# A change to a kernel

A Trainium2 kernel in raw Bass. Each change is traced through the code before it is run; then its result is given, and at the end why.

## The inputs

From the reference program:

~~~python
kernel_name = 'mk_macaron_d1_jaxref_r8_86c20f'
_drawn_inputs = setup_inputs
def setup_inputs(seed: int=0):
    np.random.seed(seed)
    _w = jnp.asarray
    def _L0_attn_setup():
        import jax, jax.numpy as jnp
        import numpy as np
        H = 512
        D = H // 4
        key = jax.random.key(seed)
        k1, k2, k3, k4, k5 = jax.random.split(key, 5)
        x = jax.random.normal(k1, (4, 512, H), dtype=jnp.float32)
        s_in = 1.0 / np.sqrt(H)
        Wqkv = jax.random.normal(k2, (H, 3 * D), dtype=jnp.float32) * s_in
        bqkv = jax.random.normal(k3, (3 * D,), dtype=jnp.float32) * 0.01
        Wo = jax.random.normal(k4, (D, H), dtype=jnp.float32) * (1.0 / np.sqrt(D))
        bo = jax.random.normal(k5, (H,), dtype=jnp.float32) * 0.01
        return {'x': x, 'Wqkv': Wqkv, 'bqkv': bqkv, 'Wo': Wo, 'bo': bo}
    _L0_attn_in = _L0_attn_setup()
    def _L0_ffn_setup():
        import jax, jax.numpy as jnp
        import numpy as np
        DIM = 512
        INTER = 128
        E = 16
        GROUPS = 4
        LIM = 2
        K = 2
        SHARED_INTER = 2 * INTER
        SCALE = 1.0
        key = jax.random.key(seed)
        ks = jax.random.split(key, 16)
        def n(k, shape, s=0.02):
            return jax.random.normal(k, shape, jnp.float32) * s
        return {'x': jax.random.normal(ks[0], (1, 256, DIM), jnp.float32), 'router_w': n(ks[1], (DIM, E)), 'router_b': n(ks[2], (E,)), 'router_bias': n(ks[3], (E,), 1.0), 'ew1': n(ks[4], (E, DIM, INTER)), 'eb1': n(ks[5], (E, INTER)), 'ew2': n(ks[6], (E, DIM, INTER)), 'eb2': n(ks[7], (E, INTER)), 'ew3': n(ks[8], (E, INTER, DIM)), 'eb3': n(ks[9], (E, DIM)), 'sw1': n(ks[10], (DIM, SHARED_INTER)), 'sb1': n(ks[11], (SHARED_INTER,)), 'sw2': n(ks[12], (DIM, SHARED_INTER)), 'sb2': n(ks[13], (SHARED_INTER,)), 'sw3': n(ks[14], (SHARED_INTER, DIM)), 'sb3': n(ks[15], (DIM,))}
    _L0_ffn_in = _L0_ffn_setup()
    _d = {'L0_attn_x': _L0_attn_in['x'], 'L0_attn_Wqkv': _L0_attn_in['Wqkv'], 'L0_attn_bqkv': _L0_attn_in['bqkv'], 'L0_attn_Wo': _L0_attn_in['Wo'], 'L0_attn_bo': _L0_attn_in['bo'], 'L0_ffn_router_w': _L0_ffn_in['router_w'], 'L0_ffn_router_b': _L0_ffn_in['router_b'], 'L0_ffn_router_bias': _L0_ffn_in['router_bias'], 'L0_ffn_ew1': _L0_ffn_in['ew1'], 'L0_ffn_eb1': _L0_ffn_in['eb1'], 'L0_ffn_ew2': _L0_ffn_in['ew2'], 'L0_ffn_eb2': _L0_ffn_in['eb2'], 'L0_ffn_ew3': _L0_ffn_in['ew3'], 'L0_ffn_eb3': _L0_ffn_in['eb3'], 'L0_ffn_sw1': _L0_ffn_in['sw1'], 'L0_ffn_sb1': _L0_ffn_in['sb1'], 'L0_ffn_sw2': _L0_ffn_in['sw2'], 'L0_ffn_sb2': _L0_ffn_in['sb2'], 'L0_ffn_sw3': _L0_ffn_in['sw3'], 'L0_ffn_sb3': _L0_ffn_in['sb3']}
    _x0 = _d['L0_attn_x']
    _d['L0_attn_x'] = jax.random.normal(jax.random.fold_in(jax.random.key(seed), 1), (4, 512, 512), dtype=_x0.dtype)
    del _x0
    return _d
def setup_inputs(seed=0):
    import zlib
    import numpy as np
    out = dict(_drawn_inputs(seed))
    spreads = {}
    factors = {'L0_attn_bqkv': 5.206,
     'L0_attn_bo': 5.815,
     'L0_ffn_router_w': 8.0,
     'L0_ffn_router_b': 198.504,
     'L0_ffn_eb1': 8.0,
     'L0_ffn_eb2': 8.0,
     'L0_ffn_sb1': 33.4,
     'L0_ffn_sb2': 32.104}
    for name, (base, spread) in spreads.items():
        noise = np.random.default_rng([zlib.crc32(name.encode()), seed]).standard_normal(out[name].shape)
        drawn = base * np.exp(spread * noise) if base else spread * noise
        out[name] = jnp.asarray(drawn.astype(out[name].dtype))
    for name, factor in factors.items():
        out[name] = (out[name] * factor).astype(out[name].dtype)
    return out
~~~

## The kernel

This version passes the check below. Parts that the changes do not touch are left out, as marked.

~~~python
import concourse.bass as bass
from concourse import mybir
from contextlib import ExitStack
P = 128
D = 512
KC = D // P
T = 2048
NT = T // P
G = 4
GT = NT // G
GW = GT * P
E = 16
EG = 4
TOPK = 2
FI = 128
SI = 256
SF = SI // P
HD = 128
EPS = 1e-5
SCALE = float(HD) ** -0.5
NB = (TOPK * T + E * (P - 1)) // P
NBP = NB + 1
LOW = -3.0e38
OUTSIDE = 1 << 20
C_ID, C_R, C_B = 0, 128, 256
C_REV16 = C_B + NBP
C_REV4 = C_REV16 + 16
C_THR = C_REV4 + 4
C_TK = C_THR + 16
C_P = C_TK + 32
C_EMOD = C_P + 1
C_MASK = C_EMOD + 1
C_SB1 = C_MASK + 3
C_SB2 = C_SB1 + 2
C_BQKV = C_SB2 + 2
C_RB = C_BQKV + 3
C_RBIAS = C_RB + 16
NKEEP = C_RBIAS + 16
S_TRI, S_SELS, S_SELO, S_SELV, S_B12, S_B3 = 0, 128, 256, 384, 512, 768
NONCE = 768 + 512
def macaron_kernel(nc, x_in, keep_in, once_in, rw_in, w12_in, w3_in, sw12_in, sw3_in, wqkv_in, wo_in, out):
    F32, BF16, I32, U32 = mybir.dt.float32, mybir.dt.bfloat16, mybir.dt.int32, mybir.dt.uint32
    ALU, ACT, AX = mybir.AluOpType, mybir.ActivationFunctionType, mybir.AxisListType
    with ExitStack() as ctx:
        def sb(name, shape, dt=F32):
            return ctx.enter_context(nc.sbuf_tensor(name, shape, dt))
        def sem(name):
            return ctx.enter_context(nc.semaphore(name))
        bank = [ctx.enter_context(nc.psum_tensor(f"bank{i}", [P, 512], F32)) for i in range(8)]
# ... lines 50 to 63 left out
        eoh = sb("eoh", [P, NBP], BF16)
        gates = sb("gates", [P, TOPK, NT])
        eid = sb("eid", [1, NBP], I32)
        gidx = sb("gidx", [P, NBP], U32)
# ... lines 68 to 74 left out
        mhalf = sb("mhalf", [P, GT])
        slot_f = sb("slot_f", [P, TOPK * NT])
        slot_i = sb("slot_i", [P, TOPK * NT], I32)
        r_i = sb("r_i", [P, TOPK * NT], I32)
        b_i = sb("b_i", [P, TOPK * NT], I32)
        r_f = sb("r_f", [P, TOPK * NT])
        b_f = sb("b_f", [P, TOPK * NT])
        nmax = sb("nmax", [P, GT])
        rsum = sb("rsum", [P, GT])
        rinv = sb("rinv", [P, GT])
        s16 = sb("s16", [P, 16 * 6])
        xn = sb("xn", [P, 2, D])
        xT = sb("xT", [P, 3, KC, GW])
        shared = sb("shared", [P, 4 * 512])
        work = sb("work", [P, 5888])
        sh_h = shared[:, 0:1024].rearrange("p (f n) -> p f n", f=SF)
        sh_u = shared[:, 1024:1536]
        yin = shared[:, :].rearrange("p (s k n) -> p s k n", s=2, k=2)
        wqkv = work[:, 0:1536].rearrange("p (c n) -> p c n", c=KC)
        wo = work[:, 1536:2048]
# ... lines 95 to 109 left out
        xn_d = [nc.dram_tensor(f"xn_d{l}", [T, D], F32) for l in range(2)]
        y_d = [nc.dram_tensor(f"y_d{l}", [TOPK * T, D], F32) for l in range(2)]
        keep_in_s, once_s, rw_s, x_s = sem("keep_loaded"), sem("once_loaded"), sem("rw_loaded"), [sem(f"x_loaded{g}") for g in range(G)]
        sw12_s, sw3_s, w12_s, w3_s = sem("sw12_loaded"), sem("sw3_loaded"), sem("w12_loaded"), sem("w3_loaded")
        attw_s = sem("attn_weights_loaded")
        consts_s = sem("consts_ready")
        mhalf_s = sem("mhalf_ready")
        vstep = sem("vector_step")
        var_s = sem("variance_ready")
        rstd_s = sem("rstd_ready")
        xn_s = sem("xn_ready")
        xn_out = [sem("xn_stored0"), sem("xn_stored1")]
        tr_s = sem("transposed")
        trc_s = sem("transposed_copied")
        logit_s = sem("logits_done")
        gu_s = sem("shared_gate_up_done")
        shact_s = sem("shared_act_done")
        shmul_s = sem("shared_mul_done")
        z_s = sem("shared_out_done")
        zc_s = sem("shared_out_copied")
        zadd_s = sem("shared_added")
        lb_s = sem("router_exp_in")
        ex_s = sem("router_exp_done")
        chosen_s = sem("chosen_ready")
        prefix_s = sem("prefix_done")
        onehot_s = sem("onehots_ready")
        table_s = sem("table_done")
        index_s = sem("indices_ready")
        gi_s, si_s = sem("gather_index"), sem("scatter_index")
        got_s = [sem("gathered0"), sem("gathered1")]
        put_s = [sem("scattered0"), sem("scattered1")]
        gT_s, gTc_s = sem("block_transposed"), sem("block_transposed_copied")
        egu_s, esilu_s, eh_s = sem("block_gate_up"), sem("block_silu"), sem("block_h")
        ehT_s, ehTc_s = sem("block_h_transposed"), sem("block_h_transposed_copied")
        ed_s, yo_s = sem("block_down"), sem("block_out_ready")
        yin_s = [sem("results_loaded0"), sem("results_loaded1")]
        ysc_s = sem("results_scaled")
        ysc2_s = sem("results_summed")
        comb_s = sem("combined")
        qkv_s, qkvc_s = sem("qkv_done"), sem("qkv_copied")
        sc_s, nmax_s, exp_s, prob_s = sem("scores_done"), sem("row_max_ready"), sem("exp_done"), sem("probs_ready")
        pv_s, pvc_s, o_s, att_s = sem("pv_done"), sem("pv_copied"), sem("attn_out_done"), sem("attn_added")
        out_s = sem("out_stored")
        LN_ORDER = [("f0", 0), ("f0", 1), ("f0", 2), ("f0", 3), ("a", 0), ("a", 1), ("f1", 0), ("a", 2), ("f1", 1),
                    ("a", 3), ("f1", 2), ("f1", 3)]
        LN_AT = {key: GT * n for n, key in enumerate(LN_ORDER)}
        TR_ORDER = [("f0", 0), ("f0", 1), ("f0", 2), ("f0", 3), ("a", 0), ("a", 1), ("p", 0), ("f1", 0), ("a", 2), ("p", 1),
                    ("f1", 1), ("a", 3), ("p", 2), ("f1", 2), ("p", 3), ("f1", 3)]
        TR_AT = {key: GT * n for n, key in enumerate(TR_ORDER)}
        def stores_before(kind, g, i):
            n = 0
            for key in LN_ORDER:
                for j in range(GT):
                    if key == (kind, g) and j == i:
                        return n
                    if key[0] != "a" and j % 2 == i % 2:
                        n += 1
        XT_SLOT = {("f0", g): g % 3 for g in range(G)} | {("a", g): 2 for g in range(G)} | {("f1", g): g % 3 for g in range(G)}
        SH = lambda l, g: l * G + g
        block = ctx.enter_context(nc.Block())
        @block.sync
        def _(sp):
            def store_xn(l, g):
                for i in range(GT):
                    j = LN_AT[f"f{l}", g] + i
                    t = g * GT + i
                    sp.wait_ge(xn_s, j + 1)
                    sp.dma_start(xn_d[l][t * P:(t + 1) * P, :], xn[:, i % 2, :]).then_inc(xn_out[i % 2], 16)
            def load_results(l, g):
                yv = y_d[l].rearrange("(k t p) n -> t p k n", k=TOPK, p=P)
                for i in range(GT):
                    n = l * NT + g * GT + i
                    if n % NT == 0:
                        for s in range(2):
                            sp.wait_ge(put_s[s], 16 * (l + 1) * ((NB + 1 - s) // 2))
                        sp.wait_ge(z_s, GT * G * (l + 1))
                        sp.wait_ge(shmul_s, SF * G * (l + 1))
                    if n % NT >= 2:
                        sp.wait_ge(comb_s, n - 1)
                    sp.dma_start(yin[:, i % 2, :, :], yv[g * GT + i]).then_inc(yin_s[i % 2], 16)
            def store_out(g):
                for t in range(g * GT, (g + 1) * GT):
                    sp.wait_ge(comb_s, NT + t + 1)
                    sp.dma_start(out[t * P:(t + 1) * P, :], x[:, t, :]).then_inc(out_s, 16)
            xv = x_in.rearrange("(t p) n -> p t n", p=P)
            sp.dma_start(x[:, 0:GT, :], xv[:, 0:GT, :]).then_inc(x_s[0], 16)
            sp.dma_start(keep[:, :], keep_in).then_inc(keep_in_s, 16)
            sp.dma_start(rw[:, :, :], rw_in).then_inc(rw_s, 16)
            sp.dma_start(sw12[:, :, :], sw12_in).then_inc(sw12_s, 16)
            sp.dma_start(x[:, GT:2 * GT, :], xv[:, GT:2 * GT, :]).then_inc(x_s[1], 16)
            sp.dma_start(work[:, 0:NONCE], once_in).then_inc(once_s, 16)
            sp.dma_start(sw3[:, :, :], sw3_in).then_inc(sw3_s, 16)
            for g in range(2, G):
                sp.dma_start(x[:, g * GT:(g + 1) * GT, :], xv[:, g * GT:(g + 1) * GT, :]).then_inc(x_s[g], 16)
            store_xn(0, 0)
            for g in range(1, G):
                store_xn(0, g)
            sp.wait_ge(index_s, 1)
            sp.dma_start(wqkv, wqkv_in).then_inc(attw_s, 16)
            sp.dma_start(wo, wo_in).then_inc(attw_s, 16)
            load_results(0, 0)
            load_results(0, 1)
            load_results(0, 2)
            store_xn(1, 0)
            load_results(0, 3)
            store_xn(1, 1)
            store_xn(1, 2)
            store_xn(1, 3)
            for g in range(G):
                load_results(1, g)
                if g:
                    store_out(g - 1)
            store_out(G - 1)
            sp.wait_ge(out_s, 16 * NT)
        @block.gpsimd
        def _(pool):
            def rsqrt(n):
                pool.wait_ge(var_s, n + 1)
                pool.tensor_tensor(rstd[:, :], veps[:, :], mhalf[:, :], ALU.pow).then_inc(rstd_s, 1)
            def shared_part(l, g):
                u = SH(l, g)
                for f in range(SF):
                    pool.wait_ge(shact_s, u * 2 * SF + 2 * f + 2)
                    pool.tensor_tensor(sh_h[:, f, :], sh_h[:, f, :], sh_u, ALU.mult).then_inc(shmul_s, 1)
                for i in range(GT):
                    t = g * GT + i
                    pool.wait_ge(zc_s, u * GT + i + 1)
                    pool.tensor_tensor(x[:, t, :], x[:, t, :], sh_z[:, i % 2, :], ALU.add).then_inc(zadd_s, 1)
            def combine(l, g):
                for i in range(GT):
                    t = g * GT + i
                    n = l * NT + t
                    pool.wait_ge(yin_s[i % 2], 16 * (n // 2 + 1))
                    if n % NT == 0:
                        pool.wait_ge(zadd_s, GT * G * (l + 1))
                    for k in range(TOPK):
                        pool.tensor_scalar(yin[:, i % 2, k, :], yin[:, i % 2, k, :], gates[:, k, t:t + 1], None,
                                           ALU.mult).then_inc(ysc_s, 1)
                    pool.wait_ge(ysc_s, TOPK * n + 2)
                    pool.tensor_tensor(yin[:, i % 2, 0, :], yin[:, i % 2, 0, :], yin[:, i % 2, 1, :], ALU.add).then_inc(ysc2_s, 1)
                    pool.wait_ge(ysc2_s, n + 1)
                    pool.tensor_tensor(x[:, t, :], x[:, t, :], yin[:, i % 2, 0, :], ALU.add).then_inc(comb_s, 1)
            last_token, last_result = pool.to_reg(T - 1), pool.to_reg(TOPK * T - 1)
            def gather(l, b, q, s):
                pool.tensor_copy(gi[:, s:s + 1], gidx[:, bass.ds(b, 1)]).then_inc(gi_s, 1)
                pool.drain()
                pool.indirect_dma_start(xg[:, s, :], None, xn_d[l][:, :], bass.IndirectOffsetOnAxis(ap=gi[:, s:s + 1], axis=0),
                                        bounds_check=last_token, oob_is_err=False).then_inc(got_s[s], 16)
            def scatter(l, b, s):
                pool.wait_ge(yo_s, l * NB + b + 1)
                pool.tensor_copy(si[:, s:s + 1], sidx[:, bass.ds(b, 1)]).then_inc(si_s, 1)
                pool.drain()
                pool.indirect_dma_start(y_d[l][:, :], bass.IndirectOffsetOnAxis(ap=si[:, s:s + 1], axis=0), yo[:, s, :], None,
                                        bounds_check=last_result, oob_is_err=False).then_inc(put_s[s], 16)
            def experts(l):
                pool.wait_ge(index_s, l + 1)
                for s in range(2):
                    pool.wait_ge(xn_out[s], 16 * (l + 1) * NT // 2)
                gather(l, 0, 0, 0)
                gather(l, 1, 0, 1)
                with pool.Fori(0, NB - 3, 2) as b:
                    for s in range(2):
                        pool.wait_ge(gT_s, b + (l * NB + s + 1))
                        gather(l, b + (s + 2), 0, s)
                        scatter(l, b + s, s)
                for b in range(NB - 3, NB):
                    s = b % 2
                    if b + 2 < NB:
                        pool.wait_ge(gT_s, l * NB + b + 1)
                        gather(l, b + 2, 0, s)
                    scatter(l, b, s)
            pool.memset(mhalf[:, :], -0.5).then_inc(mhalf_s, 1)
            pool.wait_ge(mhalf_s, 1)
            rsqrt(0)
            rsqrt(1)
            shared_part(0, 0)
            rsqrt(2)
            rsqrt(3)
            for g in range(1, G):
                shared_part(0, g)
            experts(0)
            combine(0, 0)
            rsqrt(4)
            combine(0, 1)
            rsqrt(5)
            rsqrt_n = 6
            for g in range(1, G):
                if g + 1 < G:
                    combine(0, g + 1)
                rsqrt(rsqrt_n)
                rsqrt_n += 1
                if g + 1 < G:
                    rsqrt(rsqrt_n)
                    rsqrt_n += 1
            rsqrt(rsqrt_n)
            for g in range(G):
                shared_part(1, g)
            experts(1)
            for g in range(G):
                combine(1, g)
        @block.scalar
        def _(act):
            def copy_T(kind, g, i):
                key = (kind, g)
                k = TR_AT[key] + i
                act.wait_ge(tr_s, k + 1)
                if kind == "p":
                    dst = pT[:, i % 2, :, :]
                else:
                    dst = xT[:, XT_SLOT[key], :, i * P:(i + 1) * P]
                nc.scalar.activation(dst, bank[k % 2][:, :].rearrange("p (c n) -> p c n", c=KC), ACT.Copy).then_inc(trc_s, 1)
            def shared_part(l, g):
                u = SH(l, g)
                for f in range(SF):
                    act.wait_ge(gu_s, u * 2 * SF + 2 * f + 1)
                    if u:
                        act.wait_ge(z_s, u * GT)
                    nc.scalar.activation(sh_h[:, f, :], bank[3][:, :], ACT.Silu, bias=keep[:, C_SB1 + f:C_SB1 + f + 1]).then_inc(shact_s, 1)
                    act.wait_ge(gu_s, u * 2 * SF + 2 * f + 2)
                    if u or f:
                        act.wait_ge(shmul_s, u * SF + f)
                    nc.scalar.activation(sh_u, bank[4][:, :], ACT.Identity, bias=keep[:, C_SB2 + f:C_SB2 + f + 1]).then_inc(shact_s, 1)
                for i in range(GT):
                    n = u * GT + i
                    act.wait_ge(z_s, n + 1)
                    if n >= 2:
                        act.wait_ge(zadd_s, n - 1)
                    nc.scalar.activation(sh_z[:, i % 2, :], bank[6 + i % 2][:, :], ACT.Copy, scale=0.5).then_inc(zc_s, 1)
            def attn_copies(g, n):
                act.wait_ge(qkv_s, 3 * g + n + 1)
                if n < 2:
                    nc.scalar.activation([qT, kT][n], bank[3 + n][:, :], ACT.Identity, bias=keep[:, C_BQKV + n:C_BQKV + n + 1]).then_inc(qkvc_s, 1)
                else:
                    nc.scalar.activation(v, bank[5][:, :].rearrange("p (t n) -> p t n", t=GT), ACT.Copy).then_inc(qkvc_s, 1)
            def exp(g, i):
                act.wait_ge(nmax_s, g * GT + i + 1)
                nc.scalar.activation(prob[:, i % 2, :], bank[3 + i % 2][:, :], ACT.Exp, bias=nmax[:, i:i + 1], scale=SCALE,
                                     accum_out=rsum[:, i:i + 1]).then_inc(exp_s, 1)
            def copy_pv(g, i):
                n = g * GT + i
                act.wait_ge(pv_s, n + 1)
                nc.scalar.activation(oT[:, i % 2, :], bank[6][:, 0:P], ACT.Copy).then_inc(pvc_s, 1)
            def softmax_part(g):
# ... lines 353 to 361 left out
            def router_exp(l):
                act.wait_ge(lb_s, l + 1)
                nc.scalar.activation(work[:, 0:NT * E], work[:, 0:NT * E], ACT.Exp).then_inc(ex_s, 1)
            def block_act(l, b, s):
                q = l * NB + b
                act.wait_ge(egu_s, q + 1)
                nc.scalar.activation(e_silu[:, s, :], bank[3 + s][:, 0:FI], ACT.Silu).then_inc(esilu_s, 1)
            def block_copy_T(l, b, s):
                act.wait_ge(gT_s, b + (l * NB + 1))
                nc.scalar.activation(xgT[:, s, :, :], bank[s][:, :].rearrange("p (c n) -> p c n", c=KC), ACT.Copy).then_inc(gTc_s, 1)
            def experts(l):
                block_copy_T(l, 0, 0)
                with act.Fori(0, NB - 1, 2) as b:
                    for s in range(2):
                        block_act(l, b + s, s)
                        block_copy_T(l, b + (s + 1), 1 - s)
                block_act(l, NB - 1, 0)
            act.wait_ge(keep_in_s, 16)
            for i in range(GT):
                copy_T("f0", 0, i)
            act.dma_start(w12[:, :, :], w12_in).then_inc(w12_s, 16)
            act.dma_start(w3[:, :], w3_in).then_inc(w3_s, 16)
            act.wait_ge(consts_s, 1)
            shared_part(0, 0)
            for g in range(1, G):
                for i in range(GT):
                    copy_T("f0", g, i)
            router_exp(0)
            for g in range(1, G):
# ... lines 391 to 400 left out
            for g in range(1, G):
                last = g == G - 1
                attn_copies(g, 0)
                if not last:
                    copy_T("f1", g - 1, 0)
                    copy_T("f1", g - 1, 1)
                attn_copies(g, 1)
                if not last:
                    copy_T("f1", g - 1, 2)
                    copy_T("f1", g - 1, 3)
                attn_copies(g, 2)
                for i in range(GT):
                    copy_T(*(("f1", g - 1) if last else ("a", g + 1)), i)
                softmax_part(g)
            shared_part(1, 0)
            for i in range(GT):
                copy_T("f1", 3, i)
            router_exp(1)
            for g in range(1, G):
# ... lines 420 to 422 left out
        def _(pe):
            def fill_T(kind, g, i):
                k = TR_AT[kind, g] + i
                pe.wait_ge(xn_s, LN_AT[kind, g] + i + 1)
                if k >= 2:
                    pe.wait_ge(trc_s, k - 1)
                for c in range(KC):
                    ins = pe.transpose(bank[k % 2][:, c * P:(c + 1) * P], xn[:, i % 2, c * P:(c + 1) * P], ident)
                ins.then_inc(tr_s, 1)
            def router(l, g, i):
                key = (f"f{l}", g)
                t = g * GT + i
                pe.wait_ge(trc_s, TR_AT[key] + i + 1)
                for c in range(KC):
                    ins = pe.matmul(bank[2][:, t * E:(t + 1) * E], xT[:, XT_SLOT[key], c, i * P:(i + 1) * P], rw[:, c, :],
                                    start=(c == 0), stop=(c == KC - 1))
                if i == GT - 1:
                    ins.then_inc(logit_s, 1)
            def ffn_tiles(l, g, tiles, flush=False):
                for i in tiles:
                    fill_T(f"f{l}", g, i)
                    if i:
                        router(l, g, i - 1)
                if flush:
                    router(l, g, GT - 1)
            def shared_part(l, g):
                u = SH(l, g)
                src = xT[:, XT_SLOT[f"f{l}", g], :, :]
                for m in range(2 * SF):
                    if u * 2 * SF + m >= 2:
                        pe.wait_ge(shact_s, u * 2 * SF + m - 1)
                    col = (m // 2) * P + (m % 2) * SI
                    for c in range(KC):
                        ins = pe.matmul(bank[3 + m % 2][:, :], sw12[:, c, col:col + P], src[:, c, :], start=(c == 0), stop=(c == KC - 1))
                    ins.then_inc(gu_s, 1)
                pe.wait_ge(shmul_s, (u + 1) * SF)
                for i in range(GT):
                    n = u * GT + i
                    if n >= 2:
                        pe.wait_ge(zc_s, n - 1)
                    if l and g == 0 and i == 1:
                        pe.wait_ge(att_s, NT)
                    o = bank[6 + i % 2][:, :]
                    pe.matmul(o, sel_sb3[:, :], b3[:, :], start=True, stop=False)
                    for f in range(SF):
                        ins = pe.matmul(o, sh_h[:, f, i * P:(i + 1) * P], sw3[:, f, :], start=False, stop=(f == SF - 1))
                    ins.then_inc(z_s, 1)
            def prefix(l):
                chosen = work[:, 4480:4608].bitcast(BF16)
                pe.wait_ge(chosen_s, l + 1)
                pe.matmul(bank[0][:, 0:NT * E], tri[:, :], chosen, start=True, stop=True)
                pe.matmul(bank[1][:, 0:NT * E], ones[:, :], chosen, start=True, stop=True).then_inc(prefix_s, 1)
            def table(l):
                ohr = work[:, 0:2048].bitcast(BF16)
                obv = work[:, 2048:2048 + 48 * 32].bitcast(BF16)
                pe.wait_ge(onehot_s, l + 1)
                for n in range(TOPK * NT):
                    ins = pe.matmul(bank[0][:, 0:2 * NBP], ohr[:, n * P:(n + 1) * P], obv[:, n * 2 * NBP:(n + 1) * 2 * NBP],
                                    start=(n == 0), stop=(n == TOPK * NT - 1))
                ins.then_inc(table_s, 1)
            def qkv(g, n):
# ... lines 484 to 501 left out
            def scores(g, i):
                if i == 0:
                    pe.wait_ge(qkvc_s, 3 * g + 2)
                if i >= 2:
                    pe.wait_ge(exp_s, g * GT + i - 1)
                pe.matmul(bank[3 + i % 2][:, :], qT[:, i * P:(i + 1) * P], kT, start=True, stop=True).then_inc(sc_s, 1)
            def probs_T(g, i):
                k = TR_AT["p", g] + i
                pe.wait_ge(prob_s, g * GT + i + 1)
                pe.wait_ge(trc_s, k - 1)
                for t in range(GT):
                    ins = pe.transpose(bank[k % 2][:, t * P:(t + 1) * P], prob[:, i % 2, t * P:(t + 1) * P], ident)
                ins.then_inc(tr_s, 1)
# ... lines 515 to 523 left out
            def out_proj(g, i):
                n = g * GT + i
                pe.wait_ge(pvc_s, n + 1)
                if n:
                    pe.wait_ge(att_s, n)
                pe.matmul(bank[7][:, :], sel_bo[:, :], b3[:, :], start=True, stop=False)
                pe.matmul(bank[7][:, :], oT[:, i % 2, :], wo, start=False, stop=True).then_inc(o_s, 1)
# ... lines 531 to 543 left out
            def block_T(l, b, s, q16):
                pe.wait_ge(got_s[s], q16)
                pe.wait_ge(gTc_s, b + (l * NB - 1)) if not (l == 0 and isinstance(b, int) and b < 2) else None
                for c in range(KC):
                    ins = pe.transpose(bank[s][:, c * P:(c + 1) * P], xg[:, s, c * P:(c + 1) * P], ident)
                ins.then_inc(gT_s, 1)
            def block_gate_up(l, b, s):
                e = pe.value_load(eid[0:1, bass.ds(b, 1)], min_val=0, max_val=E - 1)
                pe.wait_ge(gTc_s, b + (l * NB + 1))
                if not (l == 0 and isinstance(b, int) and b < 2):
                    pe.wait_ge(eh_s, b + (l * NB - 1))
                o = bank[3 + s][:, 0:2 * FI]
# ... lines 556 to 559 left out
            def block_h_T(l, b, s):
                pe.wait_ge(eh_s, b + (l * NB + 1))
                if not (l == 0 and isinstance(b, int) and b == 0):
                    pe.wait_ge(ehTc_s, b + l * NB)
                pe.transpose(bank[5][:, 0:P], e_h[:, s, :], ident).then_inc(ehT_s, 1)
            def block_down(l, b, s):
                e = pe.value_load(eid[0:1, bass.ds(b, 1)], min_val=0, max_val=E - 1)
                pe.wait_ge(ehTc_s, b + (l * NB + 1))
                if not (l == 0 and isinstance(b, int) and b < 2):
                    pe.wait_ge(yo_s, b + (l * NB - 1))
                o = bank[6 + s][:, :]
                pe.matmul(o, eoh[:, bass.ds(b, 1)].to_broadcast([P, P]), b3[:, :], start=True, stop=False)
                pe.matmul(o, e_hT[:, s, :], w3[:, bass.ds(e * D, D)], start=False, stop=True).then_inc(ed_s, 1)
            def experts(l):
                pe.wait_ge(index_s, l + 1)
                if l == 0:
                    pe.wait_ge(w12_s, 16)
                    pe.wait_ge(w3_s, 16)
                base = [16 * l * ((NB + 1 - s) // 2) for s in range(2)]
                block_T(l, 0, 0, base[0] + 16)
                block_gate_up(l, 0, 0)
                block_T(l, 1, 1, base[1] + 16)
                block_h_T(l, 0, 0)
                block_gate_up(l, 1, 1)
                block_T(l, 2, 0, base[0] + 32)
                pe.wait_ge(zc_s, NT * (l + 1))
                block_down(l, 0, 0)
                block_h_T(l, 1, 1)
                with pe.Fori(2, NB - 1, 2) as b:
                    block_gate_up(l, b, 0)
                    block_T(l, b + 1, 1, b * 8 + (base[1] + 16))
                    block_down(l, b - 1, 1)
                    block_h_T(l, b, 0)
                    block_gate_up(l, b + 1, 1)
                    block_T(l, b + 2, 0, b * 8 + (base[0] + 32))
                    block_down(l, b, 0)
                    block_h_T(l, b + 1, 1)
                block_gate_up(l, NB - 1, 0)
                block_down(l, NB - 2, 1)
                block_h_T(l, NB - 1, 0)
                block_down(l, NB - 1, 0)
# ... lines 601 to 629 left out
                if not last:
                    ffn_tiles(1, g - 1, (2, 3), True)
                qkv(g, 2)
                if last:
                    ffn_tiles(1, g - 1, range(GT), True)
                else:
                    for i in range(GT):
                        fill_T("a", g + 1, i)
                softmax_part(g)
            shared_part(1, 0)
            ffn_tiles(1, 3, range(GT), True)
            shared_part(1, 1)
            prefix(1)
            shared_part(1, 2)
            table(1)
            shared_part(1, 3)
            experts(1)
        @block.vector
        def _(ve):
            steps = [0]
            def settle(ins):
                steps[0] += 1
                ins.then_inc(vstep, 1)
                ve.wait_ge(vstep, steps[0])
            def kc(c, n):
                return keep[:, c:c + n]
            def norm(kind, g):
                n = LN_AT[kind, g] // GT
                if kind == "f0":
                    ve.wait_ge(x_s[g], 16)
                elif kind == "a":
                    ve.wait_ge(comb_s, (g + 1) * GT)
                for i in range(GT):
                    ins = ve.bn_stats(st6[:, i, :], x[:, g * GT + i, :])
                settle(ins)
                for i in range(GT):
                    ins = ve.bn_aggr(mv[:, i, :], st6[:, i, :])
                settle(ins)
                ve.tensor_scalar(veps[:, :], mv[:, :, 1], EPS, None, ALU.add).then_inc(var_s, 1)
                ve.wait_ge(rstd_s, n + 1)
                for i in range(GT):
                    j = LN_AT[kind, g] + i
                    if j >= 2:
                        before = LN_ORDER[(j - 2) // GT]
                        ve.wait_ge(tr_s, TR_AT[before] + (j - 2) % GT + 1)
                        if stores_before(kind, g, i):
                            ve.wait_ge(xn_out[i % 2], 16 * stores_before(kind, g, i))
                    ve.tensor_scalar(xn[:, i % 2, :], x[:, g * GT + i, :], mv[:, i, 0:1], rstd[:, i:i + 1], ALU.subtract,
                                     ALU.mult).then_inc(xn_s, 1)
            def attn(g):
                def row_max(i):
                    ve.wait_ge(sc_s, g * GT + i + 1)
                    settle(ve.tensor_reduce(rinv[:, i:i + 1], bank[3 + i % 2][:, :], AX.X, ALU.max))
                    ve.tensor_scalar(nmax[:, i:i + 1], rinv[:, i:i + 1], -SCALE, None, ALU.mult).then_inc(nmax_s, 1)
                def scale(i):
                    ve.wait_ge(exp_s, g * GT + i + 1)
                    settle(ve.reciprocal(rinv[:, i:i + 1], rsum[:, i:i + 1]))
                    ve.tensor_scalar(prob[:, i % 2, :], prob[:, i % 2, :], rinv[:, i:i + 1], None, ALU.mult).then_inc(prob_s, 1)
                def add(i):
                    t = g * GT + i
                    ve.wait_ge(o_s, t + 1)
                    ve.tensor_tensor(x[:, t, :], x[:, t, :], bank[7][:, :], ALU.add).then_inc(att_s, 1)
# ... lines 692 to 703 left out
            def first_max(out, vals, tmp, red, rev, shape):
                n = shape[-1]
                settle(ve.tensor_reduce(red, vals, AX.X, ALU.max))
                settle(ve.tensor_tensor(tmp, vals, red.unsqueeze(2).to_broadcast(shape), ALU.is_equal))
                settle(ve.tensor_tensor(tmp, tmp, rev, ALU.mult))
                settle(ve.tensor_reduce(red, tmp, AX.X, ALU.max))
                settle(ve.tensor_tensor(out, tmp, red.unsqueeze(2).to_broadcast(shape), ALU.is_equal))
            NE = NT * E
            A = [work[:, n * NE:(n + 1) * NE] for n in range(8)]
            te = lambda a: a.rearrange("p (t e) -> p t e", e=E)
            S3 = [P, NT, E]
            def route_choose(l):
# ... lines 716 to 725 left out
                settle(ve.reciprocal(red, red))
                settle(ve.tensor_tensor(te(sc), te(lg), red.unsqueeze(2).to_broadcast(S3), ALU.mult))
                settle(ve.tensor_tensor(te(sc), te(sc), kc(C_RBIAS, E).unsqueeze(1).to_broadcast(S3), ALU.add))
                sh4 = [P, NT, EG]
# ... lines 730 to 732 left out
                settle(ve.tensor_copy(gk, g1))
                settle(ve.scalar_tensor_tensor(out=gm, in0=g1, scalar=LOW, in1=gm, op0=ALU.mult, op1=ALU.add))
                first_max(g1, gm, gt_, red, rev4, sh4)
                settle(ve.tensor_tensor(gk, gk, g1, ALU.add))
                settle(ve.tensor_scalar(gk, gk, -1.0, -LOW, ALU.add, ALU.mult))
                s64 = [P, NT * EG, E // EG]
                settle(ve.tensor_tensor(ms.rearrange("p (a b) -> p a b", b=E // EG), sc.rearrange("p (a b) -> p a b", b=E // EG),
                                        gk.rearrange("p t j -> p (t j)").unsqueeze(2).to_broadcast(s64), ALU.add))
                rev16 = kc(C_REV16, E).unsqueeze(1).to_broadcast(S3)
                for k in range(TOPK):
                    first_max(te(oh[k]), te(ms), te(tmp), red, rev16, S3)
                    settle(ve.tensor_tensor(tmp, oh[k], sc, ALU.mult))
                    settle(ve.tensor_reduce(red, te(tmp), AX.X, ALU.add))
                    if k == 0:
                        settle(ve.scalar_tensor_tensor(out=ms, in0=oh[0], scalar=LOW, in1=ms, op0=ALU.mult, op1=ALU.add))
                    settle(ve.tensor_scalar(gates[:, k, :], red, 0.5, None, ALU.mult))
                chosen = work[:, 4480:4608].bitcast(BF16)
                ve.tensor_tensor(chosen, oh[0], oh[1], ALU.add).then_inc(chosen_s, 1)
            def route_slots(l):
                oh = [A[4], A[5]]
                tot = [work[:, 6 * NE + n * 384:6 * NE + (n + 1) * 384].rearrange("p (t e) -> p t e", e=E) for n in range(2)]
                PAD = 8
                cnt, nblk, start, tmp16, end = (s16[:, 16 * n:16 * n + 16] for n in range(1, 6))
                cmp = A[0].rearrange("p (a b) -> p a b", b=16)
                slot = te(A[1])
                ve.wait_ge(prefix_s, l + 1)
                ve.memset(tot[0][:, 0:PAD, :], 0.0)
                ve.memset(tot[1][:, 0:PAD, :], 0.0)
                settle(ve.tensor_copy(tot[0][:, PAD:, :], te(bank[1][:, 0:NE])))
                for n, d in enumerate((1, 2, 4, 8)):
                    a, b = tot[n % 2], tot[1 - n % 2]
                    settle(ve.tensor_tensor(b[:, PAD:, :], a[:, PAD:, :], a[:, PAD - d:PAD + NT - d, :], ALU.add))
                incl = tot[0]
                settle(ve.tensor_copy(cnt, incl[:, PAD + NT - 1, :]))
                sh = [P, E, 16]
                settle(ve.tensor_tensor(cmp, cnt.unsqueeze(2).to_broadcast(sh), kc(C_THR, 16).unsqueeze(1).to_broadcast(sh), ALU.is_gt))
                settle(ve.tensor_reduce(nblk, cmp, AX.X, ALU.add))
                settle(ve.tensor_tensor(cmp, kc(C_THR, 16).unsqueeze(2).to_broadcast(sh), kc(C_THR, 16).unsqueeze(1).to_broadcast(sh), ALU.is_gt))
                settle(ve.tensor_tensor(cmp, cmp, nblk.unsqueeze(1).to_broadcast(sh), ALU.mult))
                settle(ve.tensor_reduce(start, cmp, AX.X, ALU.add))
                settle(ve.tensor_tensor(end, start, nblk, ALU.add))
                settle(ve.tensor_scalar(start, start, float(P), None, ALU.mult))
                settle(ve.tensor_tensor(slot, te(bank[0][:, 0:NE]), incl[:, PAD - 1:PAD + NT - 1, :], ALU.add))
                settle(ve.tensor_tensor(slot, slot, start.unsqueeze(1).to_broadcast(S3), ALU.add))
                for k in range(TOPK):
                    settle(ve.tensor_tensor(te(A[2]), slot, te(oh[k]), ALU.mult))
                    settle(ve.tensor_reduce(slot_f[:, k * NT:(k + 1) * NT], te(A[2]), AX.X, ALU.add))
                settle(ve.tensor_copy(slot_i[:, :], slot_f[:, :]))
                settle(ve.tensor_scalar(r_i[:, :], slot_i[:, :], P - 1, None, ALU.bitwise_and))
                settle(ve.tensor_scalar(b_i[:, :], slot_i[:, :], 7, None, ALU.logical_shift_right))
                settle(ve.tensor_copy(r_f[:, :], r_i[:, :]))
                settle(ve.tensor_copy(b_f[:, :], b_i[:, :]))
                ecmp = work[:, 2048:2048 + NBP * E].rearrange("p (b e) -> p b e", e=E)
                she = [P, NBP, E]
                eb = work[:, 3072:3072 + NBP]
                settle(ve.tensor_tensor(ecmp, kc(C_B, NBP).unsqueeze(2).to_broadcast(she), end.unsqueeze(1).to_broadcast(she), ALU.is_ge))
                settle(ve.tensor_reduce(eb, ecmp, AX.X, ALU.add))
                settle(ve.tensor_scalar(eb, eb, float(E - 1), None, ALU.min))
                settle(ve.tensor_copy(eid[0:1, :], eb[0:1, :]))
                settle(ve.tensor_scalar(eoh[:, :], eb, keep[:, C_EMOD:C_EMOD + 1], None, ALU.is_equal))
                NK = TOPK * NT
                ohr = work[:, 0:2048].bitcast(BF16).rearrange("p (n r) -> p n r", r=P)
                obv = work[:, 2048:2048 + NBP * NK].bitcast(BF16).rearrange("p (n v b) -> p n v b", v=2, b=NBP)
                shb = [P, NK, NBP]
                settle(ve.tensor_tensor(ohr, kc(C_R, P).unsqueeze(1).to_broadcast([P, NK, P]), r_f[:, :].unsqueeze(2).to_broadcast([P, NK, P]), ALU.is_equal))
                ob = work[:, 3584:3584 + NBP * NK // 2].bitcast(BF16).rearrange("p (n b) -> p n b", b=NBP)
                settle(ve.tensor_tensor(ob, kc(C_B, NBP).unsqueeze(1).to_broadcast(shb), b_f[:, :].unsqueeze(2).to_broadcast(shb), ALU.is_equal))
                settle(ve.tensor_tensor(obv[:, :, 0, :], ob, kc(C_TK, NK).unsqueeze(2).to_broadcast(shb), ALU.mult))
                ve.tensor_scalar(obv[:, :, 1, :], ob, keep[:, C_P:C_P + 1], None, ALU.mult).then_inc(onehot_s, 1)
            def route_index(l):
                tk, pos, row, none = (work[:, 64 * n:64 * n + NBP] for n in range(4))
                ri = work[:, 256:256 + NBP].bitcast(I32)
                ni = work[:, 320:320 + NBP].bitcast(I32)
                ve.wait_ge(table_s, l + 1)
                settle(ve.tensor_copy(tk, bank[0][:, 0:NBP]))
                settle(ve.tensor_scalar(none, tk, 0.0, float(OUTSIDE), ALU.is_equal, ALU.mult))
                settle(ve.tensor_scalar(row, tk, -1.0, float(P), ALU.add, ALU.mult))
                settle(ve.tensor_tensor(row, row, bank[0][:, NBP:2 * NBP], ALU.add))
                settle(ve.tensor_scalar(row, row, 0.0, None, ALU.max))
                settle(ve.tensor_tensor(pos, row, none, ALU.add))
                settle(ve.tensor_copy(sidx[:, :], pos))
                settle(ve.tensor_scalar(pos, row, float(T), -float(T), ALU.is_ge, ALU.mult))
                settle(ve.tensor_tensor(row, row, pos, ALU.add))
                settle(ve.tensor_tensor(row, row, none, ALU.add))
                ve.tensor_copy(gidx[:, :], row).then_inc(index_s, 1)
            def block_h(l, b, s):
                ve.wait_ge(esilu_s, b + (l * NB + 1))
                ve.tensor_tensor(e_h[:, s, :], e_silu[:, s, :], bank[3 + s][:, FI:2 * FI], ALU.mult).then_inc(eh_s, 1)
            def block_hT(l, b, s):
                ve.wait_ge(ehT_s, b + (l * NB + 1))
                ve.tensor_copy(e_hT[:, s, :], bank[5][:, 0:P]).then_inc(ehTc_s, 1)
            def block_out(l, b, s, q16=None):
                ve.wait_ge(ed_s, b + (l * NB + 1))
                if q16 is not None:
                    ve.wait_ge(put_s[s], q16)
                ve.tensor_copy(yo[:, s, :], bank[6 + s][:, :]).then_inc(yo_s, 1)
            def experts(l):
                base = [16 * l * ((NB + 1 - s) // 2) for s in range(2)]
                block_h(l, 0, 0)
                block_hT(l, 0, 0)
                block_h(l, 1, 1)
                block_out(l, 0, 0, base[0] or None)
                block_hT(l, 1, 1)
                block_h(l, 2, 0)
                block_out(l, 1, 1, base[1] or None)
                block_hT(l, 2, 0)
                with ve.Fori(3, NB - 1, 2) as b:
                    block_h(l, b, 1)
                    block_out(l, b - 1, 0, b * 8 + (base[0] - 8))
                    block_hT(l, b, 1)
                    block_h(l, b + 1, 0)
                    block_out(l, b, 1, b * 8 + (base[1] - 8))
                    block_hT(l, b + 1, 0)
                block_out(l, NB - 1, 0, base[0] + 8 * (NB - 1))
            norm("f0", 0)
            once = lambda c, n: work[:, c:c + n]
            ve.wait_ge(once_s, 16)
# ... lines 850 to 856 left out
            NR = 2 * FI + D
# ... lines 858 to 863 left out
            settle(ve.tensor_tensor(raw, raw, mid, ALU.subtract))
            m = [keep[:, C_MASK + n:C_MASK + n + 1] for n in range(3)]
            settle(ve.tensor_scalar(acc, hi, m[0], None, ALU.mult))
            settle(ve.scalar_tensor_tensor(out=acc, in0=mid, scalar=m[1], in1=acc, op0=ALU.mult, op1=ALU.add))
            settle(ve.scalar_tensor_tensor(out=acc, in0=raw, scalar=m[2], in1=acc, op0=ALU.mult, op1=ALU.add))
            settle(ve.tensor_copy(b12[:, :], acc[:, 0:2 * FI]))
            ve.tensor_copy(b3[:, :], acc[:, 2 * FI:NR]).then_inc(consts_s, 1)
            for g in range(1, G):
                norm("f0", g)
            route_choose(0)
            route_slots(0)
            route_index(0)
            experts(0)
            norm("a", 0)
            norm("a", 1)
            attn(0)
            for g in range(1, G):
                norm("f1", g - 1)
                if g + 1 < G:
                    norm("a", g + 1)
                attn(g)
            norm("f1", G - 1)
            route_choose(1)
            route_slots(1)
            route_index(1)
            experts(1)
def kernel(**inputs):
    import numpy as np
    import concourse.bacc as bacc
    from concourse.bass_utils import run_bass_kernel_spmd
    a = {k.removeprefix("L0_"): np.asarray(v, dtype=None) for k, v in inputs.items()}
    f32 = np.float32
    keep = np.zeros((P, NKEEP), f32)
    p = np.arange(P)
    keep[:, C_ID:C_ID + P] = np.eye(P, dtype=f32)
    keep[:, C_R:C_R + P] = np.arange(P)
    keep[:, C_B:C_B + NBP] = np.arange(NBP)
    keep[:, C_REV16:C_REV16 + 16] = 16 - np.arange(16)
    keep[:, C_REV4:C_REV4 + 4] = 4 - np.arange(4)
    keep[:, C_THR:C_THR + 16] = P * np.arange(16)
    keep[:, C_TK:C_TK + 32] = 1 + np.arange(32)
    keep[:, C_P] = p
    keep[:, C_EMOD] = np.where(p < 3 * E, p % E, -1)
    part = np.full(P, -1)
    part[:3 * E] = np.arange(3 * E) // E
    part[3 * E:3 * E + 9] = np.arange(9) % 3
    for n in range(3):
        keep[:, C_MASK + n] = part == n
    keep[:, C_SB1:C_SB1 + 2] = a["ffn_sb1"].reshape(SF, P).T
    keep[:, C_SB2:C_SB2 + 2] = a["ffn_sb2"].reshape(SF, P).T
    keep[:, C_BQKV:C_BQKV + 3] = a["attn_bqkv"].reshape(3, HD).T
    keep[:, C_RB:C_RB + E] = a["ffn_router_b"]
    keep[:, C_RBIAS:C_RBIAS + E] = a["ffn_router_bias"]
    once = np.zeros((P, NONCE), f32)
    once[:, S_TRI:S_TRI + P] = p[:, None] < p[None, :]
    once[3 * E:3 * E + 3, S_SELS:S_SELS + P] = 1
    once[3 * E + 3:3 * E + 6, S_SELO:S_SELO + P] = 1
    once[3 * E + 6:3 * E + 9, S_SELV:S_SELV + P] = 1
    for n in range(3):
        once[n * E:(n + 1) * E, S_B12:S_B12 + FI] = a["ffn_eb1"]
        once[n * E:(n + 1) * E, S_B12 + FI:S_B12 + 2 * FI] = a["ffn_eb2"]
        once[n * E:(n + 1) * E, S_B3:S_B3 + D] = a["ffn_eb3"]
    once[3 * E:3 * E + 3, S_B3:S_B3 + D] = a["ffn_sb3"]
    once[3 * E + 3:3 * E + 6, S_B3:S_B3 + D] = a["attn_bo"]
    once[3 * E + 6:3 * E + 9, S_B12:S_B12 + HD] = a["attn_bqkv"][2 * HD:]
    chunks = lambda w: w.reshape(-1, P, w.shape[-1]).transpose(1, 0, 2)
    both = np.stack([a["ffn_ew1"], a["ffn_ew2"]], axis=2)
    arrays = {
        "x_in": a["attn_x"].reshape(T, D),
        "keep_in": keep,
        "once_in": once,
        "rw_in": chunks(a["ffn_router_w"]),
        "w12_in": both.reshape(E, KC, P, 2 * FI).transpose(2, 1, 0, 3).reshape(P, KC, E * 2 * FI),
        "w3_in": a["ffn_ew3"].transpose(1, 0, 2).reshape(P, E * D),
        "sw12_in": chunks(np.concatenate([a["ffn_sw1"], a["ffn_sw2"]], axis=1)),
        "sw3_in": chunks(a["ffn_sw3"]),
        "wqkv_in": chunks(a["attn_Wqkv"]),
        "wo_in": a["attn_Wo"],
    }
    arrays = {k: np.ascontiguousarray(v) for k, v in arrays.items()}
    nc = bacc.Bacc("TRN2", target_bir_lowering=False, num_devices=1)
    ins = [nc.dram_tensor(k, v.shape, mybir.dt.from_np(v.dtype), kind="ExternalInput").ap() for k, v in arrays.items()]
    out = nc.dram_tensor("out", (T, D), mybir.dt.float32, kind="ExternalOutput").ap()
    macaron_kernel(nc, *ins, out)
    r = run_bass_kernel_spmd(nc, [arrays], core_ids=[0])
    return r.results[0]["out"].reshape(G, GW, D)
~~~

## The check

Each version is built for the chip and then run in the instruction-level simulator with its race detector on. The run must end, and the outputs must be finite and agree with the reference within bounds. A version can fail by a data race, a semaphore race, a deadlock, NaN or inf, wrong values, a read of memory that it has not written, or a refusal by the build. The simulator fills memory that was never written with NaN and refuses most reads of bytes that still belong to an earlier tile.

## Change 1, to the kernel above

~~~diff
--- before.py
+++ after.py
@@ -136,6 +136,7 @@
         table_s = sem("table_done")
         index_s = sem("indices_ready")
         gi_s, si_s = sem("gather_index"), sem("scatter_index")
+        started_s = sem("indirect_dmas_started")
         got_s = [sem("gathered0"), sem("gathered1")]
         put_s = [sem("scattered0"), sem("scattered1")]
         gT_s, gTc_s = sem("block_transposed"), sem("block_transposed_copied")
@@ -143,8 +144,6 @@
         ehT_s, ehTc_s = sem("block_h_transposed"), sem("block_h_transposed_copied")
         ed_s, yo_s = sem("block_down"), sem("block_out_ready")
         yin_s = [sem("results_loaded0"), sem("results_loaded1")]
-        ysc_s = sem("results_scaled")
-        ysc2_s = sem("results_summed")
         comb_s = sem("combined")
         qkv_s, qkvc_s = sem("qkv_done"), sem("qkv_copied")
         sc_s, nmax_s, exp_s, prob_s = sem("scores_done"), sem("row_max_ready"), sem("exp_done"), sem("probs_ready")
@@ -235,30 +234,18 @@
                     t = g * GT + i
                     pool.wait_ge(zc_s, u * GT + i + 1)
                     pool.tensor_tensor(x[:, t, :], x[:, t, :], sh_z[:, i % 2, :], ALU.add).then_inc(zadd_s, 1)
-            def combine(l, g):
-                for i in range(GT):
-                    t = g * GT + i
-                    n = l * NT + t
-                    pool.wait_ge(yin_s[i % 2], 16 * (n // 2 + 1))
-                    if n % NT == 0:
-                        pool.wait_ge(zadd_s, GT * G * (l + 1))
-                    for k in range(TOPK):
-                        pool.tensor_scalar(yin[:, i % 2, k, :], yin[:, i % 2, k, :], gates[:, k, t:t + 1], None,
-                                           ALU.mult).then_inc(ysc_s, 1)
-                    pool.wait_ge(ysc_s, TOPK * n + 2)
-                    pool.tensor_tensor(yin[:, i % 2, 0, :], yin[:, i % 2, 0, :], yin[:, i % 2, 1, :], ALU.add).then_inc(ysc2_s, 1)
-                    pool.wait_ge(ysc2_s, n + 1)
-                    pool.tensor_tensor(x[:, t, :], x[:, t, :], yin[:, i % 2, 0, :], ALU.add).then_inc(comb_s, 1)
             last_token, last_result = pool.to_reg(T - 1), pool.to_reg(TOPK * T - 1)
             def gather(l, b, q, s):
                 pool.tensor_copy(gi[:, s:s + 1], gidx[:, bass.ds(b, 1)]).then_inc(gi_s, 1)
-                pool.drain()
+                pool.wait_ge(gi_s, b + (l * NB + 1))
+                pool.sem_inc(started_s)
                 pool.indirect_dma_start(xg[:, s, :], None, xn_d[l][:, :], bass.IndirectOffsetOnAxis(ap=gi[:, s:s + 1], axis=0),
                                         bounds_check=last_token, oob_is_err=False).then_inc(got_s[s], 16)
             def scatter(l, b, s):
                 pool.wait_ge(yo_s, l * NB + b + 1)
                 pool.tensor_copy(si[:, s:s + 1], sidx[:, bass.ds(b, 1)]).then_inc(si_s, 1)
-                pool.drain()
+                pool.wait_ge(si_s, b + (l * NB + 1))
+                pool.sem_inc(started_s)
                 pool.indirect_dma_start(y_d[l][:, :], bass.IndirectOffsetOnAxis(ap=si[:, s:s + 1], axis=0), yo[:, s, :], None,
                                         bounds_check=last_result, oob_is_err=False).then_inc(put_s[s], 16)
             def experts(l):
@@ -288,25 +275,11 @@
             for g in range(1, G):
                 shared_part(0, g)
             experts(0)
-            combine(0, 0)
-            rsqrt(4)
-            combine(0, 1)
-            rsqrt(5)
-            rsqrt_n = 6
-            for g in range(1, G):
-                if g + 1 < G:
-                    combine(0, g + 1)
-                rsqrt(rsqrt_n)
-                rsqrt_n += 1
-                if g + 1 < G:
-                    rsqrt(rsqrt_n)
-                    rsqrt_n += 1
-            rsqrt(rsqrt_n)
+            for n in range(G, len(LN_ORDER)):
+                rsqrt(n)
             for g in range(G):
                 shared_part(1, g)
             experts(1)
-            for g in range(G):
-                combine(1, g)
         @block.scalar
         def _(act):
             def copy_T(kind, g, i):
@@ -653,11 +626,23 @@
                 ve.wait_ge(vstep, steps[0])
             def kc(c, n):
                 return keep[:, c:c + n]
+            def combine(l, g):
+                for i in range(GT):
+                    t = g * GT + i
+                    n = l * NT + t
+                    ve.wait_ge(yin_s[i % 2], 16 * (n // 2 + 1))
+                    if n % NT == 0:
+                        ve.wait_ge(zadd_s, GT * G * (l + 1))
+                    settle(ve.scalar_tensor_tensor(out=x[:, t, :], in0=yin[:, i % 2, 0, :], scalar=gates[:, 0, t:t + 1],
+                                                   in1=x[:, t, :], op0=ALU.mult, op1=ALU.add))
+                    ve.scalar_tensor_tensor(out=x[:, t, :], in0=yin[:, i % 2, 1, :], scalar=gates[:, 1, t:t + 1],
+                                            in1=x[:, t, :], op0=ALU.mult, op1=ALU.add).then_inc(comb_s, 1)
             def norm(kind, g):
                 n = LN_AT[kind, g] // GT
                 if kind == "f0":
                     ve.wait_ge(x_s[g], 16)
                 elif kind == "a":
+                    combine(0, g)
                     ve.wait_ge(comb_s, (g + 1) * GT)
                 for i in range(GT):
                     ins = ve.bn_stats(st6[:, i, :], x[:, g * GT + i, :])
@@ -887,6 +872,8 @@
             route_slots(1)
             route_index(1)
             experts(1)
+            for g in range(G):
+                combine(1, g)
 def kernel(**inputs):
     import numpy as np
     import concourse.bacc as bacc
~~~

### Trace

1. Hunks in order.
   - a) Adds semaphore `started_s`.
   - b) Deletes `ysc_s` and `ysc2_s`.
   - c) Deletes Pool's `combine`. In `gather` and `scatter`, `pool.drain()` becomes a wait on `gi_s` or `si_s`, followed by `pool.sem_inc(started_s)`.
   - d) Pool's tail becomes `rsqrt(4..11)` after `experts(0)`, then the layer 1 shared parts and `experts(1)`.
   - e) The vector engine gains `combine(l, g)`, which touches `yin`, `gates`, `x`, `yin_s`, `zadd_s` and `comb_s`; `norm("a", g)` now calls `combine(0, g)`.
   - f) The vector tail runs `combine(1, g)` for four groups.

2. Semaphores, a and b. `started_s` is incremented and no wait names it, so no wait can be met wrongly. The only printed waits on `ysc_s` and `ysc2_s` were inside the deleted Pool `combine`. Does any printed line still use them? None does. The `pool.sem_inc` default amount is not printed, but nothing depends on the value.

3. Gather count. NB = (4096 + 2032) // 128 = 47. `gather(l, 0)` and `gather(l, 1)` wait for `gi_s` of 47l+1 and 47l+2. `Fori(0, 44, 2)` at b=0 gathers blocks 2 and 3, waiting for 47l+3 and 47l+4; at b=20 it gathers 22 and 23, waiting for 47l+23 and 47l+24; its last trip, b=42, gathers 44 and 45. The tail at b=44 gathers 46, waiting for 47l+47. Each threshold equals the number of index copies issued so far, so each wait covers its own copy. The Trainium skill's GPSIMD engine reference says an instruction's completion semaphore fires once all eight cores are done and their writes have landed, so the indirect DMA sees its indices without the drain.

4. Scatter count. The loop scatters 0..43 and the tail 44, 45, 46, so `si_s` reaches 47l+b+1 exactly. Can `si[:, s]` be rewritten while the earlier scatter of that slot reads it? `scatter` first waits `yo_s >= l*NB + b + 1`, and `block_out` for b waits `put_s[s]` for b-2, so the slot is free. For `gi`, the next copy follows `gT_s`, which follows `got_s[s]`. At the start of layer 1 it follows `index_s` 2. Nothing is exposed.

5. Vector operands in `combine`. `scalar_tensor_tensor` takes `yin`, a `[P, 1]` slice of `gates` and `x`, all fp32 in SBUF with 128 partitions: legal. The first instruction writes `x[:, t, :]` and `settle` waits for it before the second reads it. At n=0 the wait `zadd_s >= 16` covers all Pool adds of layer 0, and at n=16 the wait is for 32. `gates` is written on the vector engine with settled instructions. The math, x + g0·y0 + g1·y1, matches the removed one up to rounding. SP reloads a `yin` slot only after `comb_s` n-1, which counts the second instruction of tile n-2, the last reader. Data ordering here holds.

6. Pool's `rsqrt`. `LN_ORDER` has 12 entries; Pool does 0..3, then `range(4, 12)`. The vector engine raises `var_s` in the same order: a0, a1, f1-0, a2, f1-1, a3, f1-2, f1-3. No count is missing.

7. Moving `combine` changes when `comb_s` advances, and SP's stream waits on it. SP runs
   `load_results(0, 0)`, `load_results(0, 1)`, `load_results(0, 2)`, `store_xn(1, 0)`, `load_results(0, 3)`.
   The wait is `if n % NT >= 2: sp.wait_ge(comb_s, n - 1)`.
   - n=0, 1: no comb wait; n=2 needs 1; n=7 needs 6.
   - n=8 needs 7, n=9 needs 8.
   - n=10 needs 9, n=11 needs 10.
   The vector engine runs `norm("a", 0)` (tiles 0..3, `comb_s` 4), `norm("a", 1)` (`comb_s` 8), `attn(0)`, then `norm("f1", 0)`, and only then `norm("a", 2)`, which holds `combine(0, 2)`. So with `comb_s` at 8, SP issues the loads for n=8 and n=9 and stops at n=10, needing 9.

8. Question: can `norm("f1", 0)` finish while SP stands at n=10? Its tile loop has
   `ve.wait_ge(xn_out[i % 2], 16 * stores_before(kind, g, i))`.
   Run `stores_before("f1", 0, 0)`: each f0 group adds j=0 and j=2, giving 8; the "a" groups add nothing; it returns 8 at j=0. The f0 stores give `xn_out[0]` = 128, so tile 0 passes. Tile 1 likewise needs 128 on `xn_out[1]`.
   Run `stores_before("f1", 0, 2)`: 8 again, then within f1-0 j=0 adds one, and it returns 9. Tile 2 therefore needs `xn_out[0] >= 144`, the completed store of f1-0 tile 0. That store is only in `store_xn(1, 0)`, behind `load_results(0, 2)` on SP.

9. Closing the circle. SP at n=10 waits for `comb_s` 9. That increment is issued by the vector engine in `combine(0, 2)` for n=8, after `norm("f1", 0)`. The vector engine at f1-0 tile 2 waits for `xn_out[0]` 144, which needs SP past n=11. Is there another issuer of `comb_s`? Pool's was deleted. Another issuer of the `xn_out` increments? Only `store_xn` on SP. In the old version Pool ran `combine(0, 2)` before `rsqrt(6)`, independently of the vector stream, so SP could reach the store. The printed lines suffice; the omitted part of `attn` precedes this point and cannot supply `comb_s` 9, since `load_results` ties n to combined tiles in order.

10. Remaining places. The layer 1 tail: `load_results(1, g)` needs only earlier combines, and `store_out(g-1)` waits for `comb_s` 16+4g, which `combine(1, ·)` would give without depending on the store. That part alone would run. Part of `attn` and `softmax_part` is left out and is not judged.

11. Weighing. Index ordering, operand legality and `x` ordering close. The cycle of step 9 depends on program order and fixed counts, so it holds on every schedule: SP holds at the tile 10 load and the vector engine at the third tile of `norm("f1", 0)`. Nothing earlier in the printed code shows a race. The forecast is a hang midway through the attention phase.

Verdict before the run: it deadlocks (chance of passing: 2 in 100).

### Result

The version deadlocked.

~~~text
DeadlockException: Deadlock detected!
simulate(): machine quiescent with 31 timeline(s) still parked — deadlock:
  core 0 I-119: parked on SemWait { wait: SyncWait { sync_type: semaphore, id: 154, ant_name: Some("combined"), wait_mode: sem_ge_imm, wait_value: Some(9), wait_reg: None }, receive_overhead_ns: 0 }
  core 0 I-1913: parked on SemWait { wait: SyncWait { sync_type: semaphore, id: 117, ant_name: Some("xn_ready"), wait_mode: sem_ge_imm, wait_value: Some(27), wait_reg: None }, receive_overhead_ns: 12 }
  core 0 I-3492: parked on SemWait { wait: SyncWait { sync_type: semaphore, id: 118, ant_name: Some("xn_stored0"), wait_mode: sem_ge_imm, wait_value: Some(144), wait_reg: None }, receive_overhead_ns: 7 }
  core 0 I-382: parked on SemWait { wait: SyncWait { sync_type: semaphore, id: 115, ant_name: Some("variance_ready"), wait_mode: sem_ge_imm, wait_value: Some(8), wait_reg: None }, receive_overhead_ns: 35 }
[cut]
~~~

## Trying a fix

Steps 7 to 9 found this circle: SP waits for "combined" 9, the vector engine for "xn_stored0" 144. The repair tried here matches SP's loads and stores to the vector order. Reordering SP keeps `combine` there, and mends the same slip before `load_results(0, 3)`, at n=14.

~~~diff
--- before.py
+++ after.py
@@ -209,8 +209,8 @@
             load_results(0, 0)
             load_results(0, 1)
+            store_xn(1, 0)
             load_results(0, 2)
-            store_xn(1, 0)
+            store_xn(1, 1)
             load_results(0, 3)
-            store_xn(1, 1)
             store_xn(1, 2)
             store_xn(1, 3)
~~~

The f1-0 stores need only `xn_s` 25 to 28 and now precede every load of group 2; `combine(0, 2)` follows them on the vector engine too. Group 3 repeats the pattern behind the f1-1 stores. No count or buffer changes. The risk is a fault later in attention or layer 1 that the hang hid: step 10 leaves part of `attn` unjudged. The layer 1 tail looks free of a circle, so a pass is likely. Chance of passing: 89 in 100.

The patched version passed the check.

The run confirms that the reordered SP queue frees both engines, and the rest of attention and layer 1 passes; nothing was run on a chip. The patch cures the circle and keeps `combine` on the vector engine. The loads for n=8 and n=9, and for n=12 and n=13, now queue behind the f1-0 and f1-1 stores. The second swap was not tested alone. No further printed place needs mending.

## Why change 1 failed

The rule is that an in-order queue with fixed thresholds must not wait for an increment that another queue reaches only after work standing behind that wait. It comes from the code. Before the change Pool issued `combine(0, 2)` ahead of `rsqrt(6)`, without waiting for `norm("f1", 0)`. A chip would hang as well (not run); the Trainium skill's page on debugging hangs lists unsatisfiable semaphore waits as a cause.

The trace in hindsight. The forecast before the first run was right; steps 7 to 9 decided it.

Step 9, "independently of the vector stream", is false: Pool's `combine(0, 2)` followed `rsqrt(5)`, which waits for `var_s` 6. That increment precedes `norm("f1", 0)`, so the old order still escaped.

Step 10, "`load_results(1, g)` needs only earlier combines", is false: at n=16 it waits for `put_s` 768 and 736, `z_s` 32 and `shmul_s` 16.

Step 5, "SP reloads a `yin` slot only after `comb_s` n-1", is too wide: under `if n % NT >= 2` the loads for n=16 and n=17 have no `comb_s` wait, and the `put_s`, `z_s` and `shmul_s` waits at n=16 stand before them instead.

The part of `attn` that step 10 left unjudged hid no second fault: the patched version passed.

To carry over. When work that raises a semaphore moves to another engine's queue, take each queue that waits on it and check whether work placed behind that wait is needed by the new queue before it reaches the increment.
